# A change to a kernel

A Trainium2 kernel in raw Bass. Each change is traced through the code before it is run; then its result is given, and at the end why.

## The reference

~~~python
import numpy as np
import jax
import jax.numpy as jnp
def _softmax(x, axis=-1):
    return jax.nn.softmax(x, axis=axis)
def _gelu(x):
    return jax.nn.gelu(x, approximate=True)
def _silu(x):
    return jax.nn.silu(x)
def _sigmoid(x):
    return jax.nn.sigmoid(x)
def _layernorm(x, axis=-1, eps=1e-05):
    m = jnp.mean(x, axis=axis, keepdims=True)
    v = jnp.var(x, axis=axis, keepdims=True)
    return (x - m) / jnp.sqrt(v + eps)
def _scatter_add(tgt, idx, src, axis=0):
    return tgt.at[idx].add(src)
def _segment_sum(src, seg, n):
    return jax.ops.segment_sum(src, seg, n)
kernel_name = 'mk_adj_resnorm_d1_adj_r2_415a81'
def setup_inputs(seed: int=0):
    np.random.seed(seed)
    _w = jnp.asarray
    def _rec_inputs():
        import jax
        import jax.numpy as jnp
        _gk = jax.random.key(seed)
        x = 0.0002279 + 0.9999 * jax.random.normal(jax.random.fold_in(_gk, 1), (4096, 128), jnp.float32)
        _a = jax.random.bernoulli(jax.random.fold_in(_gk, 2), 0.00195312, (4096, 4096))
        _a = jnp.logical_or(_a, jnp.swapaxes(_a, -1, -2))
        _a = jnp.logical_or(_a, jnp.eye(4096, dtype=bool))
        adj = _a.astype(jnp.int32)
        return (x, adj)
    x, adj = _rec_inputs()
    def _L0_gnn_setup():
        import jax, jax.numpy as jnp
        import numpy as np
        N, D = (4096, 128)
        key = jax.random.key(seed)
        k1, k2, k3 = jax.random.split(key, 3)
        adj = jax.random.randint(k1, (N, N), 0, 2, dtype=jnp.int32)
        emb = jax.random.normal(k2, (N, D), dtype=jnp.float32)
        attn = jax.random.normal(k3, (2 * D, 1), dtype=jnp.float32)
        return {'adj': adj, 'emb': emb, 'attn': attn}
    _L0_gnn_all = _L0_gnn_setup()
    _L0_gnn_in = {k: v for k, v in _L0_gnn_all.items() if k in ('attn',)}
    del _L0_gnn_all
    return {'x': x, 'adj': adj, 'L0_gnn_attn': _L0_gnn_in['attn']}
def reference(x, adj, L0_gnn_attn):
    import jax
    import jax.numpy as jnp
    def _L0_gnn_ref(adj, emb, attn):
        import jax, jax.numpy as jnp
        import numpy as np
        N, D = (4096, 128)
        d = emb.shape[1]
        s_i = emb @ attn[:d]
        s_j = emb @ attn[d:]
        e = jax.nn.leaky_relu(s_i + s_j.T, negative_slope=0.2)
        neg_inf = jnp.float32(-1000000000.0)
        e = e + jnp.where(adj > 0, jnp.float32(0.0), neg_inf)
        alpha = jax.nn.softmax(e, axis=1)
        return alpha @ emb
    x = _layernorm(x + _L0_gnn_ref(adj, x, L0_gnn_attn), axis=-1)
    return x
_drawn_inputs = setup_inputs
def setup_inputs(seed=0):
    import zlib
    import numpy as np
    out = dict(_drawn_inputs(seed))
    spreads = {}
    factors = {}
    for name, (base, spread) in spreads.items():
        noise = np.random.default_rng([zlib.crc32(name.encode()), seed]).standard_normal(out[name].shape)
        drawn = base * np.exp(spread * noise) if base else spread * noise
        out[name] = jnp.asarray(drawn.astype(out[name].dtype))
    for name, factor in factors.items():
        out[name] = (out[name] * factor).astype(out[name].dtype)
    return out
~~~

## The kernel

This version passes the check below.

~~~python
import concourse.bass as bass
from concourse import mybir
from contextlib import ExitStack
def gat_kernel(nc: bass.Bass, x: bass.AP, adj: bass.AP, attn: bass.AP, out: bass.AP):
    fp32 = mybir.dt.float32
    i32 = mybir.dt.int32
    u8 = mybir.dt.uint8
    u32 = mybir.dt.uint32
    ALU = mybir.AluOpType
    ACT = mybir.ActivationFunctionType
    X = mybir.AxisListType.X
    P = 128
    N, D = x.shape
    D1 = D + 1
    PITCH = D + 2
    Q = 4
    B = 32
    K = 4
    F = 2
    QC = F * B * K
    STRIPE = Q * QC
    STRIPES = N // STRIPE
    SC = F * K
    CHUNKS = STRIPES * SC
    T = 8
    ROWS = T * P
    BLOCKS = N // ROWS
    H = 2
    UROWS = ROWS // H
    G = UROWS // B
    UNITS = STRIPES * H
    ADJ_SLOTS = 4
    BYTE_SLOTS = 4
    W_SLOTS = 8
    LAST = 4
    GROUP = 2
    SLOPE = 0.2
    EPS = 1e-5
    BANK = 512
    RB = N // BANK
    S_I_BANK = [4, 5, 0, 1, 2, 3, 6, 7]
    adj_v = adj.rearrange("(u g a) (st q c) -> u st q a g c", g=G, a=B, q=Q, c=QC)
    xj_v = x.rearrange("(st q f b k) d -> q st b f (k d)", q=Q, f=F, b=B, k=K)
    xi_v = x.rearrange("(t p) d -> p t d", p=P)
    out_v = out.rearrange("(t p) d -> p t d", p=P)
    with ExitStack() as ctx:
        def sb(name, shape, dt):
            return ctx.enter_context(nc.sbuf_tensor(name, shape, dt))
        def sem(name):
            return ctx.enter_context(nc.semaphore(name))
        adj_in = sb("adj_in", [P, ADJ_SLOTS, G, QC], i32)
        mask_bytes = sb("mask_bytes", [P, BYTE_SLOTS, G, QC], u8)
        mask_t = sb("mask_t", [P, 2, F, ROWS, K], u8)
        weights = sb("weights", [P, W_SLOTS, ROWS], fp32)
        x_raw = sb("x_raw", [P, CHUNKS, D], fp32)
        xj = sb("xj", [P, CHUNKS, PITCH], fp32)
        q_row = sb("q_row", [P, N], fp32)
        prod = sb("prod", [P, CHUNKS, D], fp32)
        unused = sb("unused", [P, T, D], fp32)
        y = sb("y", [P, T, D], fp32)
        attn_i = sb("attn_i", [P, 1], fp32)
        attn_iw = sb("attn_iw", [P, P], fp32)
        attn_j = sb("attn_j", [P, D], fp32)
        ident = sb("ident", [P, P], fp32)
        ones = sb("ones", [P, P], fp32)
        s_j = sb("s_j", [P, CHUNKS], fp32)
        r_j = sb("r_j", [P, CHUNKS], fp32)
        d_j = sb("d_j", [P, CHUNKS], fp32)
        smax = sb("smax", [P, 2], fp32)
        shift = sb("shift", [P, 3], fp32)
        rden = sb("rden", [P, T], fp32)
        total = sb("total", [P, T], fp32)
        neg_mean = sb("neg_mean", [P, T], fp32)
        square_sum = sb("square_sum", [P, T], fp32)
        variance = sb("variance", [P, T], fp32)
        half = sb("half", [P, T], fp32)
        rstd = sb("rstd", [P, T], fp32)
        offset = sb("offset", [P, T], fp32)
        sig_bias = sb("sig_bias", [P, 1], fp32)
        xT = weights[:, 0:N // ROWS, :].rearrange("p w i -> p (w i)")
        banks = [ctx.enter_context(nc.psum_tensor(f"bank{i}", [P, BANK], fp32)) for i in range(8)]
        x_loaded = [sem(f"x_loaded{st}") for st in range(STRIPES)]
        attn_loaded = sem("attn_loaded")
        xi_loaded = sem("xi_loaded")
        adj_loaded = [sem(f"adj_loaded{i}") for i in range(ADJ_SLOTS)]
        out_stored = sem("out_stored")
        ident_zeroed = sem("ident_zeroed")
        consts_ready = sem("consts_ready")
        attn_wide = sem("attn_wide")
        xT_in_psum = sem("xT_in_psum")
        xT_ready = sem("xT_ready")
        s_i_in_psum = sem("s_i_in_psum")
        products_ready = sem("products_ready")
        s_j_ready = sem("s_j_ready")
        row_max_ready = sem("row_max_ready")
        max_turned = sem("max_turned")
        max_found = sem("max_found")
        max_spread = sem("max_spread")
        shift_ready = sem("shift_ready")
        factors_ready = sem("factors_ready")
        s_i_ready = sem("s_i_ready")
        q_ready = sem("q_ready")
        xj_scaled = sem("xj_scaled")
        bytes_ready = sem("bytes_ready")
        mask_ready = sem("mask_ready")
        weights_ready = sem("weights_ready")
        weights_used = sem("weights_used")
        tile_summed = sem("tile_summed")
        rden_ready = sem("rden_ready")
        y_ready = sem("y_ready")
        total_ready = sem("total_ready")
        mean_ready = sem("mean_ready")
        squares_ready = sem("squares_ready")
        variance_ready = sem("variance_ready")
        rstd_ready = sem("rstd_ready")
        offset_ready = sem("offset_ready")
        out_ready = sem("out_ready")
        block = ctx.enter_context(nc.Block())
        @block.sync
        def _(sp):
            sp.dma_start(attn_i[:], attn[0:D, :]).then_inc(attn_loaded, 16)
            sp.dma_start(attn_j[:], attn[D:2 * D, :].rearrange("d o -> o d").broadcast_to([P, D])).then_inc(attn_loaded, 16)
            for st in range(STRIPES):
                for q in range(Q):
                    sp.dma_start(x_raw[B * q:B * (q + 1), st * SC:(st + 1) * SC, :].rearrange("b (f k) d -> b f (k d)", f=F),
                                 xj_v[q, st, :, :, :]).then_inc(x_loaded[st], 16)
            def load_unit(ib, u):
                for q in range(Q):
                    sp.dma_start(adj_in[B * q:B * (q + 1), u % ADJ_SLOTS, :, :],
                                 adj_v[bass.ds(ib * H + u % H, 1), u // H, q, :, :, :].rearrange("o a g c -> (o a) g c")
                                 ).then_inc(adj_loaded[u % ADJ_SLOTS], 16)
            for u in range(ADJ_SLOTS):
                load_unit(0, u)
            for u in range(ADJ_SLOTS, UNITS):
                sp.wait_ge(bytes_ready, u - ADJ_SLOTS + 1)
                load_unit(0, u)
            with sp.Fori(1, BLOCKS) as ib:
                for u in range(UNITS):
                    sp.wait_ge(bytes_ready, ib * UNITS + (u - ADJ_SLOTS + 1))
                    load_unit(ib, u)
        @block.gpsimd
        def _(pool):
            nc.gpsimd.memset(ident[:], 0.0).then_inc(ident_zeroed, 1)
            nc.gpsimd.memset(ones[:], 1.0)
            nc.gpsimd.memset(half[:], -0.5)
            nc.gpsimd.memset(sig_bias[:], -100.0)
            pool.wait_ge(ident_zeroed, 1)
            nc.gpsimd.affine_select(out=ident[:], in_=ident[:], compare_op=ALU.not_equal, fill=1.0, base=0,
                                    pattern=[[-1, P]], channel_multiplier=1).then_inc(consts_ready, 1)
            def load_xi(ib):
                nc.gpsimd.dma_start(y[:], xi_v[:, bass.ds(ib * T, T), :]).then_inc(xi_loaded, 16)
            def statistics(call, t0, n):
                g = slice(t0, t0 + n)
                pool.wait_ge(total_ready, call + 1)
                nc.gpsimd.tensor_scalar(neg_mean[:, g], total[:, g], -1.0 / D, 0.0,
                                        ALU.mult, ALU.add).then_inc(mean_ready, 1)
                pool.wait_ge(squares_ready, call + 1)
                nc.gpsimd.tensor_scalar(variance[:, g], square_sum[:, g], 1.0 / D, EPS,
                                        ALU.mult, ALU.add).then_inc(variance_ready, 1)
                pool.wait_ge(variance_ready, call + 1)
                nc.gpsimd.tensor_tensor(rstd[:, g], variance[:, g], half[:, g], ALU.pow).then_inc(rstd_ready, 1)
                pool.wait_ge(rstd_ready, call + 1)
                nc.gpsimd.tensor_tensor(offset[:, g], neg_mean[:, g], rstd[:, g], ALU.mult).then_inc(offset_ready, 1)
            load_xi(0)
            for ib in range(BLOCKS - 1):
                statistics(ib, 0, T)
                pool.wait_ge(out_stored, 16 * (ib + 1))
                load_xi(ib + 1)
            for g in range(T // GROUP):
                statistics(BLOCKS - 1 + g, g * GROUP, GROUP)
        @block.scalar
        def _(act):
            xT_v = xT.rearrange("d (st q f b k) -> d st f k q b", q=Q, f=F, b=B, k=K)
            for m in range(CHUNKS // K):
                act.wait_ge(xT_in_psum, m + 1)
                nc.scalar.copy(xT_v[:, m // F, m % F, :, :, :],
                               banks[m % 4][:, :].rearrange("d (k q b) -> d k q b", k=K, q=Q)).then_inc(xT_ready, 1)
            act.wait_ge(shift_ready, 1)
            nc.scalar.activation(d_j[:], s_j[:], ACT.Exp, bias=shift[:, 1:2], scale=SLOPE).then_inc(factors_ready, 1)
            nc.scalar.activation(r_j[:], s_j[:], ACT.Exp, bias=shift[:, 0:1], scale=1 - SLOPE)
            nc.scalar.activation(xj[:, :, D], s_j[:], ACT.Exp, bias=shift[:, 1:2], scale=SLOPE)
            def q_factors(first, last, pieces):
                act.wait_ge(s_i_ready, pieces)
                nc.scalar.activation(q_row[:, first:last], q_row[:, first:last], ACT.Exp,
                                     bias=shift[:, 0:1], scale=SLOPE - 1).then_inc(q_ready, 1)
            q_factors(0, ROWS, ROWS // BANK)
            def to_bytes(ib, st, first=False):
                for h in range(H):
                    u = st * H + h
                    act.wait_ge(adj_loaded[u % ADJ_SLOTS], 16 * Q * (ib * (UNITS // ADJ_SLOTS) + u // ADJ_SLOTS + 1))
                    if not first:
                        act.wait_ge(mask_ready, ib * UNITS + (u - BYTE_SLOTS + 1))
                    nc.scalar.activation(mask_bytes[:, u % BYTE_SLOTS, :, :], adj_in[:, u % ADJ_SLOTS, :, :],
                                         ACT.Sigmoid, bias=sig_bias[:], scale=200.0).then_inc(bytes_ready, 1)
            def sum_rows(call, ib, t0, n):
                act.wait_ge(y_ready, ib * T + (t0 + n))
                for t in range(t0, t0 + n):
                    last = nc.scalar.activation(unused[:, t, :], y[:, t, :], ACT.Identity, accum_out=total[:, t:t + 1])
                last.then_inc(total_ready, 1)
            def sum_squares(call, t0, n):
                act.wait_ge(mean_ready, call + 1)
                for t in range(t0, t0 + n):
                    last = nc.scalar.activation(unused[:, t, :], y[:, t, :], ACT.Square, bias=neg_mean[:, t:t + 1],
                                                accum_out=square_sum[:, t:t + 1])
                last.then_inc(squares_ready, 1)
            def normalise(call, ib, t0, n):
                act.wait_ge(offset_ready, call + 1)
                for t in range(t0, t0 + n):
                    last = nc.scalar.activation(y[:, t, :], y[:, t, :], ACT.Identity, bias=offset[:, t:t + 1],
                                                scale=rstd[:, t:t + 1])
                last.then_inc(out_ready, 1)
                act.wait_ge(out_ready, call + 1)
                act.dma_start(out_v[:, bass.ds(ib * T + t0, n), :], y[:, t0:t0 + n, :]).then_inc(out_stored, 16)
            to_bytes(0, 0, first=True)
            to_bytes(0, 1, first=True)
            q_factors(ROWS, N, RB)
            to_bytes(0, 2)
            to_bytes(0, 3)
            with act.Fori(1, BLOCKS) as ib:
                to_bytes(ib, 0)
                to_bytes(ib, 1)
                sum_rows(ib - 1, ib - 1, 0, T)
                to_bytes(ib, 2)
                sum_squares(ib - 1, 0, T)
                to_bytes(ib, 3)
                normalise(ib - 1, ib - 1, 0, T)
            ib = BLOCKS - 1
            for g in range(T // GROUP):
                sum_rows(ib + g, ib, g * GROUP, GROUP)
                sum_squares(ib + g, g * GROUP, GROUP)
                normalise(ib + g, ib, g * GROUP, GROUP)
            act.wait_ge(out_stored, 16 * (ib + T // GROUP))
        @block.vector
        def _(dve):
            dve.wait_ge(attn_loaded, 32)
            dve.wait_ge(consts_ready, 1)
            nc.vector.tensor_scalar(attn_iw[:], ones[:], attn_i[:], None, ALU.mult).then_inc(attn_wide, 1)
            for st in range(STRIPES + 1):
                if st < STRIPES:
                    dve.wait_ge(x_loaded[st], 16 * Q)
                    c = slice(st * SC, (st + 1) * SC)
                    nc.vector.tensor_tensor(prod[:, c, :], x_raw[:, c, :], attn_j[:].unsqueeze(1).broadcast_to([P, SC, D]),
                                            ALU.mult).then_inc(products_ready, 1)
                if st >= 1:
                    c = slice((st - 1) * SC, st * SC)
                    dve.wait_ge(products_ready, st)
                    nc.vector.reduce_sum(s_j[:, c], prod[:, c, :], X).then_inc(s_j_ready, 1)
            dve.wait_ge(s_j_ready, STRIPES)
            nc.vector.reduce_max(smax[:, 0:1], s_j[:], X).then_inc(row_max_ready, 1)
            dve.wait_ge(max_turned, 1)
            nc.vector.reduce_max(smax[0:1, 1:2], banks[7][0:1, 0:P], X).then_inc(max_found, 1)
            dve.wait_ge(max_spread, 1)
            nc.vector.tensor_scalar(shift[:, 0:1], banks[7][:, P:P + 1], SLOPE - 1, None, ALU.mult)
            nc.vector.tensor_scalar(shift[:, 1:2], banks[7][:, P:P + 1], -SLOPE, None, ALU.mult)
            nc.vector.tensor_scalar(shift[:, 2:3], banks[7][:, P:P + 1], -1.0, None, ALU.mult).then_inc(shift_ready, 1)
            dve.wait_ge(shift_ready, 1)
            def s_i_piece(rb):
                dve.wait_ge(s_i_in_psum, rb + 1)
                nc.vector.tensor_scalar(q_row[:, rb * BANK:(rb + 1) * BANK], banks[S_I_BANK[rb]][:, :],
                                        shift[:, 2:3], None, ALU.max).then_inc(s_i_ready, 1)
            def scale_xj(st):
                c = slice(st * SC, (st + 1) * SC)
                nc.vector.tensor_tensor(xj[:, c, 0:D], x_raw[:, c, :], d_j[:, c].unsqueeze(2).broadcast_to([P, SC, D]),
                                        ALU.mult).then_inc(xj_scaled, 1)
            for rb in range(ROWS // BANK):
                s_i_piece(rb)
            dve.wait_ge(factors_ready, 1)
            scale_xj(0)
            for rb in range(ROWS // BANK, RB):
                s_i_piece(rb)
            def turn_unit(ib, st, h):
                u = st * H + h
                dve.wait_ge(bytes_ready, ib * UNITS + (u + 1))
                src = mask_bytes[:, u % BYTE_SLOTS, :, :].bitcast(u32).rearrange("p g (f w) -> p g f w", w=B)
                dst = mask_t[:, st % 2, :, :, :].rearrange("p f i k -> p f (i k)").bitcast(u32)
                nc.vector.transpose(dst[:, :, h * UROWS:(h + 1) * UROWS].rearrange("p f (g a) -> p g f a", a=B),
                                    src).then_inc(mask_ready, 1)
            def residual(ib):
                dve.wait_ge(xi_loaded, 16 * ib + 16)
                for t in range(T):
                    if t < T - 1:
                        dve.wait_ge(tile_summed, ib * (T - 1) + (t + 1))
                    else:
                        dve.wait_ge(weights_used, ib * CHUNKS + CHUNKS)
                    nc.vector.reciprocal(rden[:, t:t + 1], banks[t][:, D:D1]).then_inc(rden_ready, 1)
                    dve.wait_ge(rden_ready, ib * T + (t + 1))
                    nc.vector.scalar_tensor_tensor(y[:, t, :], banks[t][:, 0:D], rden[:, t:t + 1],
                                                   y[:, t, :], ALU.mult, ALU.add).then_inc(y_ready, 1)
            def weigh(ib, c, rows, first=False):
                if not first or c >= W_SLOTS:
                    dve.wait_ge(weights_used, ib * CHUNKS + (c - W_SLOTS + 1))
                nc.vector.scalar_tensor_tensor(
                    weights[:, c % W_SLOTS, rows], q_row[:, bass.ds(ib * ROWS + rows.start, rows.stop - rows.start)],
                    r_j[:, c:c + 1], mask_t[:, c // SC % 2, c % SC // K, rows, c % K],
                    ALU.max, ALU.mult).then_inc(weights_ready, 1)
            def stripe(ib, st, first=False, final=False):
                dve.wait_ge(mask_ready, ib * UNITS + (st + 1) * H)
                for s in range(SC):
                    c = st * SC + s
                    weigh(ib, c, slice(0, ROWS), first)
                    if s % (SC // H) == 1 and not (final and st == STRIPES - 1):
                        dve.wait_ge(weights_ready, ib * CHUNKS + (st * SC + SC))
                        if st + 1 < STRIPES:
                            turn_unit(ib, st + 1, s // (SC // H))
                        else:
                            turn_unit(ib + 1, 0, s // (SC // H))
                    if first and s == 2 and st + 1 < STRIPES:
                        scale_xj(st + 1)
                    if first and st == 2 and s == 0:
                        dve.wait_ge(q_ready, 2)
                    if not first and c == LAST - 1:
                        residual(ib - 1)
            for h in range(H):
                turn_unit(0, 0, h)
                if h == 0:
                    dve.wait_ge(q_ready, 1)
                dve.wait_ge(mask_ready, h + 1)
                for c in range(SC):
                    weigh(0, c, slice(h * UROWS, (h + 1) * UROWS), first=True)
            scale_xj(1)
            for h in range(H):
                turn_unit(0, 1, h)
            for st in range(1, STRIPES):
                stripe(0, st, first=True)
            with dve.Fori(1, BLOCKS - 1) as ib:
                for st in range(STRIPES):
                    stripe(ib, st)
            for st in range(STRIPES):
                stripe(BLOCKS - 1, st, final=True)
            residual(BLOCKS - 1)
        @block.tensor
        def _(pe):
            pe.wait_ge(consts_ready, 1)
            for m in range(CHUNKS // K):
                if m % F == 0:
                    pe.wait_ge(x_loaded[m // F], 16 * Q)
                if m >= 4:
                    pe.wait_ge(xT_ready, m - 3)
                for k in range(K):
                    last = nc.tensor.transpose(banks[m % 4][:, k * P:(k + 1) * P], x_raw[:, m * K + k, :], ident[:])
                last.then_inc(xT_in_psum, 1)
            def s_i_piece(rb):
                nc.tensor.matmul(banks[S_I_BANK[rb]][:, :], attn_iw[:], xT[:, rb * BANK:(rb + 1) * BANK],
                                 start=True, stop=True).then_inc(s_i_in_psum, 1)
            pe.wait_ge(attn_wide, 1)
            pe.wait_ge(xT_ready, CHUNKS // K)
            for rb in range(ROWS // BANK):
                s_i_piece(rb)
            pe.wait_ge(row_max_ready, 1)
            nc.tensor.transpose(banks[7][0:1, 0:P], smax[:, 0:1], ident[:]).then_inc(max_turned, 1)
            pe.wait_ge(max_found, 1)
            nc.tensor.matmul(banks[7][:, P:P + 1], ones[0:1, :], smax[0:1, 1:2], start=True, stop=True).then_inc(max_spread, 1)
            for rb in range(ROWS // BANK, RB):
                if S_I_BANK[rb] == 7:
                    pe.wait_ge(shift_ready, 1)
                s_i_piece(rb)
            pe.wait_ge(s_i_ready, RB)
            def product(c, t):
                return nc.tensor.matmul(banks[t][:, 0:D1], weights[:, c % W_SLOTS, t * P:(t + 1) * P],
                                        xj[:, c, 0:D1], start=(c == 0), stop=(c == CHUNKS - 1))
            def row_block(ib, first=False):
                for c in range(SC if first else 0, CHUNKS - LAST):
                    if first and c % SC == 0:
                        pe.wait_ge(xj_scaled, c // SC + 1)
                    pe.wait_ge(weights_ready, ib * CHUNKS + (SC + c + 1))
                    for t in range(T):
                        if c == 0:
                            pe.wait_ge(y_ready, (ib - 1) * T + (t + 1))
                        last = product(c, t)
                    last.then_inc(weights_used, 1)
                pe.wait_ge(weights_ready, ib * CHUNKS + (SC + CHUNKS))
                for t in range(T):
                    for c in range(CHUNKS - LAST, CHUNKS):
                        last = product(c, t)
                        if t == T - 1:
                            last.then_inc(weights_used, 1)
                    if t < T - 1:
                        last.then_inc(tile_summed, 1)
            pe.wait_ge(xj_scaled, 1)
            for h in range(H):
                for c in range(SC):
                    pe.wait_ge(weights_ready, h * SC + c + 1)
                    for t in range(h * T // H, (h + 1) * T // H):
                        last = product(c, t)
                    if h == H - 1:
                        last.then_inc(weights_used, 1)
            row_block(0, first=True)
            with pe.Fori(1, BLOCKS) as ib:
                row_block(ib)
_INS = ['x', 'adj', 'L0_gnn_attn']
def kernel(**inputs):
    import numpy as _np
    import concourse.bacc as _bacc
    from concourse import mybir as _mybir
    from concourse.bass_utils import run_bass_kernel_spmd as _run
    nc = _bacc.Bacc("TRN2", target_bir_lowering=False, num_devices=1)
    arrays, args = {}, []
    for name in _INS:
        a = _np.ascontiguousarray(inputs[name])
        arrays[f"in_{name}_dram"] = a
        args.append(nc.dram_tensor(f"in_{name}_dram", a.shape, _mybir.dt.from_np(a.dtype), kind="ExternalInput").ap())
    args.append(nc.dram_tensor("out_0_dram", (4096, 128), _mybir.dt.float32, kind="ExternalOutput").ap())
    gat_kernel(nc, *args)
    r = _run(nc, [arrays], core_ids=[0])
    return r.results[0]["out_0_dram"]
~~~

## The check

Each version is built for the chip and then run in the instruction-level simulator with its race detector on. The run must end, and the outputs must be finite and agree with the reference within bounds. A version can fail by a data race, a semaphore race, a deadlock, NaN or inf, wrong values, a read of memory that it has not written, or a refusal by the build. The simulator fills memory that was never written with NaN and refuses most reads of bytes that still belong to an earlier tile.

## Change 1, to the kernel above

~~~diff
--- before.py
+++ after.py
@@ -75,8 +75,11 @@
         variance = sb("variance", [P, T], fp32)
         half = sb("half", [P, T], fp32)
         rstd = sb("rstd", [P, T], fp32)
+        half_moments = sb("half_moments", [P, T, 6], fp32)
+        moments = sb("moments", [P, T, 2], fp32)
         offset = sb("offset", [P, T], fp32)
         sig_bias = sb("sig_bias", [P, 1], fp32)
+        xi = prod
         xT = weights[:, 0:N // ROWS, :].rearrange("p w i -> p (w i)")
         banks = [ctx.enter_context(nc.psum_tensor(f"bank{i}", [P, BANK], fp32)) for i in range(8)]
         x_loaded = [sem(f"x_loaded{st}") for st in range(STRIPES)]
@@ -111,6 +114,8 @@
         total_ready = sem("total_ready")
         mean_ready = sem("mean_ready")
         squares_ready = sem("squares_ready")
+        half_moments_ready = sem("half_moments_ready")
+        moments_ready = sem("moments_ready")
         variance_ready = sem("variance_ready")
         rstd_ready = sem("rstd_ready")
         offset_ready = sem("offset_ready")
@@ -134,6 +139,8 @@
             for u in range(ADJ_SLOTS, UNITS):
                 sp.wait_ge(bytes_ready, u - ADJ_SLOTS + 1)
                 load_unit(0, u)
+            sp.wait_ge(s_j_ready, STRIPES)
+            sp.dma_start(xi[:], xi_v).then_inc(xi_loaded, 16)
             with sp.Fori(1, BLOCKS) as ib:
                 for u in range(UNITS):
                     sp.wait_ge(bytes_ready, ib * UNITS + (u - ADJ_SLOTS + 1))
@@ -147,8 +154,6 @@
             pool.wait_ge(ident_zeroed, 1)
             nc.gpsimd.affine_select(out=ident[:], in_=ident[:], compare_op=ALU.not_equal, fill=1.0, base=0,
                                     pattern=[[-1, P]], channel_multiplier=1).then_inc(consts_ready, 1)
-            def load_xi(ib):
-                nc.gpsimd.dma_start(y[:], xi_v[:, bass.ds(ib * T, T), :]).then_inc(xi_loaded, 16)
             def statistics(call, t0, n):
                 g = slice(t0, t0 + n)
                 pool.wait_ge(total_ready, call + 1)
@@ -161,13 +166,20 @@
                 nc.gpsimd.tensor_tensor(rstd[:, g], variance[:, g], half[:, g], ALU.pow).then_inc(rstd_ready, 1)
                 pool.wait_ge(rstd_ready, call + 1)
                 nc.gpsimd.tensor_tensor(offset[:, g], neg_mean[:, g], rstd[:, g], ALU.mult).then_inc(offset_ready, 1)
-            load_xi(0)
             for ib in range(BLOCKS - 1):
                 statistics(ib, 0, T)
-                pool.wait_ge(out_stored, 16 * (ib + 1))
-                load_xi(ib + 1)
+            half_n = half[:, 0:GROUP]
             for g in range(T // GROUP):
-                statistics(BLOCKS - 1 + g, g * GROUP, GROUP)
+                v = slice(g * GROUP, (g + 1) * GROUP)
+                pool.wait_ge(moments_ready, (g + 1) * GROUP)
+                nc.gpsimd.tensor_scalar(variance[:, v], moments[:, v, 1], 1.0, EPS,
+                                        ALU.mult, ALU.add)
+                nc.gpsimd.tensor_scalar(neg_mean[:, v], moments[:, v, 0], -1.0, 0.0,
+                                        ALU.mult, ALU.add).then_inc(variance_ready, 1)
+                pool.wait_ge(variance_ready, BLOCKS + g)
+                nc.gpsimd.tensor_tensor(rstd[:, v], variance[:, v], half_n, ALU.pow).then_inc(rstd_ready, 1)
+                pool.wait_ge(rstd_ready, BLOCKS + g)
+                nc.gpsimd.tensor_tensor(offset[:, v], neg_mean[:, v], rstd[:, v], ALU.mult).then_inc(offset_ready, 1)
         @block.scalar
         def _(act):
             xT_v = xT.rearrange("d (st q f b k) -> d st f k q b", q=Q, f=F, b=B, k=K)
@@ -213,8 +225,8 @@
                 act.dma_start(out_v[:, bass.ds(ib * T + t0, n), :], y[:, t0:t0 + n, :]).then_inc(out_stored, 16)
             to_bytes(0, 0, first=True)
             to_bytes(0, 1, first=True)
+            to_bytes(0, 2)
             q_factors(ROWS, N, RB)
-            to_bytes(0, 2)
             to_bytes(0, 3)
             with act.Fori(1, BLOCKS) as ib:
                 to_bytes(ib, 0)
@@ -226,8 +238,6 @@
                 normalise(ib - 1, ib - 1, 0, T)
             ib = BLOCKS - 1
             for g in range(T // GROUP):
-                sum_rows(ib + g, ib, g * GROUP, GROUP)
-                sum_squares(ib + g, g * GROUP, GROUP)
                 normalise(ib + g, ib, g * GROUP, GROUP)
             act.wait_ge(out_stored, 16 * (ib + T // GROUP))
         @block.vector
@@ -275,8 +285,8 @@
                 dst = mask_t[:, st % 2, :, :, :].rearrange("p f i k -> p f (i k)").bitcast(u32)
                 nc.vector.transpose(dst[:, :, h * UROWS:(h + 1) * UROWS].rearrange("p f (g a) -> p g f a", a=B),
                                     src).then_inc(mask_ready, 1)
-            def residual(ib):
-                dve.wait_ge(xi_loaded, 16 * ib + 16)
+            def residual(ib, final=False):
+                dve.wait_ge(xi_loaded, 16)
                 for t in range(T):
                     if t < T - 1:
                         dve.wait_ge(tile_summed, ib * (T - 1) + (t + 1))
@@ -285,7 +295,13 @@
                     nc.vector.reciprocal(rden[:, t:t + 1], banks[t][:, D:D1]).then_inc(rden_ready, 1)
                     dve.wait_ge(rden_ready, ib * T + (t + 1))
                     nc.vector.scalar_tensor_tensor(y[:, t, :], banks[t][:, 0:D], rden[:, t:t + 1],
-                                                   y[:, t, :], ALU.mult, ALU.add).then_inc(y_ready, 1)
+                                                   xi[:, bass.ds(ib * T + t, 1), :].rearrange("p o d -> p (o d)"),
+                                                   ALU.mult, ALU.add).then_inc(y_ready, 1)
+                    if final:
+                        dve.wait_ge(y_ready, ib * T + (t + 1))
+                        nc.vector.bn_stats(half_moments[:, t, :], y[:, t, :]).then_inc(half_moments_ready, 1)
+                        dve.wait_ge(half_moments_ready, t + 1)
+                        nc.vector.bn_aggr(moments[:, t, :], half_moments[:, t, :]).then_inc(moments_ready, 1)
             def weigh(ib, c, rows, first=False):
                 if not first or c >= W_SLOTS:
                     dve.wait_ge(weights_used, ib * CHUNKS + (c - W_SLOTS + 1))
@@ -306,9 +322,9 @@
                             turn_unit(ib + 1, 0, s // (SC // H))
                     if first and s == 2 and st + 1 < STRIPES:
                         scale_xj(st + 1)
-                    if first and st == 2 and s == 0:
-                        dve.wait_ge(q_ready, 2)
                     if not first and c == LAST - 1:
+                        if final:
+                            dve.wait_ge(out_stored, 16 * (BLOCKS - 2))
                         residual(ib - 1)
             for h in range(H):
                 turn_unit(0, 0, h)
@@ -322,12 +338,14 @@
                 turn_unit(0, 1, h)
             for st in range(1, STRIPES):
                 stripe(0, st, first=True)
+            dve.wait_ge(q_ready, 2)
             with dve.Fori(1, BLOCKS - 1) as ib:
                 for st in range(STRIPES):
                     stripe(ib, st)
             for st in range(STRIPES):
                 stripe(BLOCKS - 1, st, final=True)
-            residual(BLOCKS - 1)
+            dve.wait_ge(out_stored, 16 * (BLOCKS - 1))
+            residual(BLOCKS - 1, final=True)
         @block.tensor
         def _(pe):
             pe.wait_ge(consts_ready, 1)
~~~

### Trace

1. The hunks in order, with N=4096, STRIPES=4, CHUNKS=32, T=8, BLOCKS=4, UNITS=8.
 - Buffers: `half_moments` [P,8,6] and `moments` [P,8,2] are added; `xi = prod` aliases [P,32,128].
 - Semaphores: `half_moments_ready` and `moments_ready` are added.
 - sync: one DMA fills all of `xi` after `s_j_ready` 4 and increments `xi_loaded` by 16.
 - gpsimd: `load_xi` and its wait on `out_stored` go; the last block derives variance, mean, `rstd` and `offset` from `moments`.
 - scalar: `to_bytes(0, 2)` moves ahead of the second `q_factors`; the last block loses `sum_rows` and `sum_squares`.
 - vector: `residual` waits `xi_loaded` 16, reads `xi`, writes `y`, and on the final call runs `bn_stats` and `bn_aggr`.
 - vector: `q_ready` 2 is waited before the Fori; `out_stored` 32 before `residual(2)` and 48 before `residual(3)`.

2. Space, in bytes per partition. The large buffers `adj_in` 65536, `mask_bytes` 16384, `mask_t` 16384, `weights` 32768, `x_raw` 16384, `xj` 16640, `q_row` 16384, `prod` 16384, `unused` 4096 and `y` 4096 come to 205056. The attention and constant tiles add 2052 and the small ones 664, giving 207772. The new 192 + 64 give 208028. The Trainium skill's SBUF page leaves about 208 KiB, so about 4,800 remain. Small padding fits in that.

3. Does the `xi` DMA overwrite `prod` while it is in use? `sp.wait_ge(s_j_ready, STRIPES)` needs four `reduce_sum` completions. Each follows its `products_ready` wait, and nothing writes `prod` afterwards. Shapes agree: `xi_v` is [128,32,128] and row (ib*8+t)*128+p sits at `xi[p, ib*8+t]`, the slice that `bass.ds(ib * T + t, 1)` takes. For ib=0, 1, 2, 3 the first index is 0, 8, 16, 24, and the last one reached is 31. `xi_loaded` has a single 16, which `residual` waits for in full. Closed.

4. Can the new position of that DMA hang? Before it stands `bytes_ready` 4 for u=7, which needs only `to_bytes(0,0)` and `(0,1)`. Those have `first=True` and no mask wait. Closed.

5. Does `to_bytes(0, 2)` before `q_factors(ROWS, N, RB)` form a cycle? Units 4 and 5 wait `mask_ready` 1 and 2. The vector engine reaches `turn_unit(0,0,0)` and `(0,0,1)` after all its `s_i_piece` calls, needing only `bytes_ready` 1 and 2, and `q_ready` 1 from the earlier call. The eight `weigh` calls between have `first=True` and c<8, so no wait on `weights_used`. `q_factors` then needs `s_i_ready` 8, already reached. No cycle.

6. Is the later `q_ready` 2 wait late enough to expose a raw `q_row`? Block 0 reads only columns 0:1024, written by the first `q_factors`. Columns 1024 and up are first read by `weigh(1, ...)` inside the Fori, after `dve.wait_ge(q_ready, 2)`. Closed.

7. Final statistics. `bn_stats` takes 128 fp32 values into six outputs, `bn_aggr` gives mean and variance in two. Its dependences are fenced: `y_ready` ib*8+t+1, then `half_moments_ready` t+1. `moments_ready` reaches 2, 4, 6, 8 and the Pool waits (g+1)*2. `variance_ready` and `rstd_ready` hold 3 from three `statistics` calls, and the waits are 4+g. `offset_ready` likewise reaches 4+g, matching `normalise(ib + g)` with call+1. The Pool's increment sits on the second `tensor_scalar`, and `pool.wait_ge(variance_ready, BLOCKS + g)` waits for it before the following instruction reads `variance`, so the first `tensor_scalar` is complete by then too. `half[:, 0:2]` is -0.5 from the memset. Counts agree.

8. Could the Pool overwrite `neg_mean`, `rstd` or `offset` while ScalarE still uses block 2's? `moments_ready` 2 comes from `residual(3)`, behind `out_stored` 48, which follows `normalise(2)`. ScalarE's overwrite of `y` follows `offset_ready`, behind `bn_aggr`. Both close.

9. Now the store of `y`. In the earlier code `residual(n)` waited `xi_loaded` 16n+16, and that load was issued after `pool.wait_ge(out_stored, 16 * (ib + 1))`. So each write of `y` followed the previous block's store. Both links are removed. What replaces them? The vector engine now has `if final: dve.wait_ge(out_stored, 16 * (BLOCKS - 2))` and the 48 before the last call.
 - `residual(0)`, Fori trip ib=1: no earlier store; nothing needed.
 - `residual(1)`, Fori trip ib=2: `stripe(ib, st)` has final=False, so there is no `out_stored` wait.
 - `residual(2)`, final stripe 0: waits 32, covering stores 0 and 1.
 - `residual(3)`: waits 48.

10. Is `residual(1)` ordered behind store 0 some other way? Its waits are `xi_loaded` 16, met long before, `tile_summed` 8 to 14, `weights_used` 64, and `rden_ready`. The nearest chain is `turn_unit(2,0,0)`, which waits `bytes_ready` 17. ScalarE gives that count in trip ib=2, after `normalise(0)` waited `out_ready` 1 and issued `act.dma_start(out_v..., y[:, t0:t0 + n, :])`. This orders ScalarE's reads and writes of `y` before `residual(1)`, but for the store only its issue. The Pool no longer waits on `out_stored`, and ScalarE waits on it only at its end. PE's `y_ready` waits concern vector writes, not the store. Per the Trainium skill's DMA page, landed data is known only from the full completion semaphore; issue gives nothing.

11. The pair is therefore the read of `y[:, 0:8, :]` by block 0's output DMA and the write of `y[:, t, :]` by `residual(1)`, with no completion wait between. In time the store probably ends first: three units of `to_bytes`, 4096 elements per partition each, precede the vector engine's `bytes_ready` 19 wait at s=1 of that stripe. At 0.83 ns per element that is some 10 us against a 512 KiB store of a few microseconds. Values would likely be right, but the order is not enforced.

12. Does sharing `out_stored` give an ambiguous wait? At 32 only stores 0 and 1 can be in flight, since store 2 needs `residual(2)`. At 48 only three exist. The end waits 112 = 16*7, three plus four stores. Deadlock at 32: `normalise(1)` needs `residual(1)` and `mask_ready` up to 20, both past. At 48, `normalise(2)` needs `residual(2)` and `mask_ready` 28, both past. No hang.

13. Weighing: operands, space, counts and values close. The unordered pair in steps 10 and 11 stands on every schedule as a missing edge, though actual overlap in time is unlikely. The forecast is that the race detector reports the store of `y` against the vector write in Fori trip 2. The remaining chance of a pass rests on a detector that sees only accesses overlapping in time.

Verdict before the run: it fails with a data race (chance of passing: 17 in 100).

### Result

The version failed with a data race.

~~~text
RaceCondition: Single-core race (core 0)
WRITE(y) without proper synchronization with prior op READ(y) that updates out_stored to 16, but this WRITE only waited on out_stored >= 0. The prior op is SDMA packets on HWDGE queue of Activation (qActDynamicHW) engines 0,1,2,3,4,5,6,7,8,9,10,11,12,13,14,15 (#0 on engine 0).
Prior Instruction I-504 : ACT DMACopy out=[dt.float32@out_0_dram_set:R[Activation_tmp_502][[128, 128], [16384, 8], [1, 128]], R64[Activation_bcreg1_lo:Activation_bcreg1_hi]] in=[dt.float32@y_set:[[1024, 128], [128, 8], [1, 128]], R64[Activation_bcreg1_lo:Activation_bcreg1_hi]] queue=qActDynamicHW mode=Copy oob_is_err=True cce_op=AluOpType.bypass single_packet=False ant_dge_precooked=True  update:S[out_stored]+=16
Current Instruction I-731 : DVE TensorScalarPtr out=[dt.float32@y_set:[[1024, 128], [1, 128]]] in=[dt.float32@bank0_set:[[512, 128], [1, 128]], dt.float32@rden_set:[[8, 128], [1, 1]], dt.float32@prod_set:R[DVE_tmp_736][[4096, 128], [1, 128]]] op0=AluOpType.mult reverse0=False op1=AluOpType.add reverse1=False apply_transpose=False is_tensor_scalar_addr=False is_scalar_tensor_tensor=True is_tensor_tensor_scan=False negate_second_output=False  update:S[y_ready]++1
~~~

## Trying a fix

Steps 9 to 11 found it: `I-504` is the ScalarE store of `y` that brings `out_stored` to 16, and `I-731` is the vector write of `y` in `residual(1)`, which waited for 0. The `if final:` guard leaves out Fori trip 2, so the wait has to follow `ib`.

~~~diff
--- before.py
+++ after.py
@@ -324,6 +324,5 @@
                         scale_xj(st + 1)
                     if not first and c == LAST - 1:
-                        if final:
-                            dve.wait_ge(out_stored, 16 * (BLOCKS - 2))
+                        dve.wait_ge(out_stored, 16 * (ib - 1))
                         residual(ib - 1)
             for h in range(H):
~~~

The wait asks for 0, 16 and 32 before `residual(0)`, `residual(1)` and `residual(2)`; 48 before `residual(3)` stays. Store 1 cannot begin before `residual(1)`, so 16 means store 0 alone. No cycle arises: the earlier wait for `bytes_ready` 19 already lies behind `normalise(0)`. Space and increments stay the same. What remains is a second fault in the new statistics path or in the reuse of `prod`; neither shows on recounting. Chance of passing: 90 in 100.

The patched version passed the check.

The pass confirms that the register-held count `16 * (ib - 1)` closes the race and that no second fault was reported; the patched version was not run on a chip. The patch cures the fault: each `residual` in the Fori and in the last block now follows the full completion of the previous store. It gives up only freedom that the program could not safely use, and the rest of the change stays.

## Why change 1 failed

Before the change, `load_xi(ib + 1)` stood behind `pool.wait_ge(out_stored, 16 * (ib + 1))`, and the wait for `xi_loaded` in `residual` carried that completion to the next write of `y`. The deciding rule is the Trainium skill's DMA page: only the full completion count tells that a DMA is done. The chip has no such edge either, so it could store overwritten rows; whether the times overlap is not run.

The trace in hindsight. The forecast was right. Step 10 decided it, with step 9 naming the removed links. One slip in step 10: "The nearest chain is `turn_unit(2,0,0)`, which waits `bytes_ready` 17". The last such wait before `residual(1)` is in `turn_unit(2,1,0)` at s=1, which waits 16+3=19, as step 11 itself uses. It too proves only issue, so the finding stands. The result settles step 13's doubt: the missing edge was reported. Step 11's timing is an estimate, not run.

To carry over. When a change removes a per-block load whose wait also held back the reuse of a buffer being stored, list every later engine write of that buffer, those inside the loop included, and find for each the wait on the full completion count of the previous store of the same bytes, made by the writing engine itself or carried to it through another engine's or a DMA's semaphore.
